# A change to a kernel

A Trainium2 kernel in raw Bass. Each change is traced through the code before it is run; then its result is given, and at the end why.

## The inputs

From the reference program:

~~~python
kernel_name = 'mk_macaron_d2_jaxref_r8_fcd4b0'
~~~

The reference program's inputs, by name, type and shape:

~~~text
L0_attn_x: float32 [16, 256, 128]
L0_attn_Wq: float32 [256, 128]
L0_attn_bq: float32 [256]
L0_attn_Wk: float32 [256, 128]
L0_attn_bk: float32 [256]
L0_attn_Wv: float32 [128, 128]
L0_attn_bv: float32 [128]
L0_attn_Wo: float32 [128, 128]
L0_attn_bo: float32 [128]
L0_attn_head_norm_w: float32 [16, 8]
L0_attn_lq1: float32 [16, 8]
L0_attn_lk1: float32 [16, 8]
L0_attn_lq2: float32 [16, 8]
L0_attn_lk2: float32 [16, 8]
L0_ffn_router_w: float32 [8, 128]
L0_ffn_experts_bias: float32 [8]
L0_ffn_w1: float32 [8, 128, 256]
L0_ffn_w3: float32 [8, 128, 256]
L0_ffn_w2: float32 [8, 256, 128]
L0_ffn_sw1: float32 [1, 128, 256]
L0_ffn_sw3: float32 [1, 128, 256]
L0_ffn_sw2: float32 [1, 256, 128]
L1_attn_q_w: float32 [128, 128]
L1_attn_k_w: float32 [128, 128]
L1_attn_v_w: float32 [128, 128]
L1_attn_o_w: float32 [128, 128]
L1_attn_cs_w1: float32 [32, 128]
L1_attn_cs_b1: float32 [32]
L1_attn_cs_w2: float32 [16, 32]
L1_attn_cs_b2: float32 [16]
L1_attn_decay_params: float32 [16, 8]
L1_ffn_ln_gamma: float32 [128]
L1_ffn_ln_beta: float32 [128]
L1_ffn_fc1_q: int32 [128, 512]
L1_ffn_fc1_scales: float32 [1, 512]
L1_ffn_fc1_bias: float32 [512]
L1_ffn_fc2_q: int32 [512, 128]
L1_ffn_fc2_scales: float32 [4, 128]
L1_ffn_fc2_bias: float32 [128]
~~~

## The kernel

This version passes the check below. Parts that the changes do not touch are left out, as marked.

~~~python
from contextlib import ExitStack
import numpy as np
import concourse.bass as bass
from concourse import mybir
F32 = mybir.dt.float32
F32R = mybir.dt.float32r
F16 = mybir.dt.float16
BF16 = mybir.dt.bfloat16
I32 = mybir.dt.int32
ALU = mybir.AluOpType
ACT = mybir.ActivationFunctionType
AX = mybir.AxisListType
P = 128
TG = 4
GN = TG * P
LN_EPS = 1e-5
REGION = 4096 + 256
PAD = 16
# ... lines 19 to 27 left out
        self.engine, self.sem, self.n = engine, sem, 0
# ... lines 29 to 33 left out
class Names:
# ... lines 35 to 41 left out
    def sem(self, name):
        sem = self.nc.alloc_semaphore(f"{self.prefix}_{name}")
        self.sems.append(sem)
        return sem
    def sb(self, name, shape, dt):
        return self.ctx.enter_context(self.nc.sbuf_tensor(f"{self.prefix}_{name}", shape, dt))
    def ps(self, name, shape, dt):
        return self.ctx.enter_context(self.nc.psum_tensor(f"{self.prefix}_{name}", shape, dt))
# ... lines 50 to 56 left out
        self.engine, self.sem, self.per_round = engine, sem, per_round
    def begin(self, g):
        self.g, self.k = g, 0
    def __call__(self, instruction, apart=None):
# ... lines 61 to 69 left out
class ExpertWeights:
    def __init__(self, nc, ctx, w, tiles):
# ... lines 72 to 75 left out
        nm = Names(nc, ctx, "exp")
# ... lines 77 to 84 left out
        self.earlier = nm.sb("earlier", [P, P], F16)
# ... lines 86 to 96 left out
        self.rows = nm.sb("rows", [P, 2, tiles], I32)
        self.gap = nm.sb("gap", [P, tiles], F32)
        self.router = nm.sb("router", [P, E], F32)
        self.before = nm.sb("before", [P, P], F32)
        self.consts_in = nm.sem("consts_in")
        rows = E * REGION + P * PAD + P
# ... lines 103 to 107 left out
    def load_consts(self, sp):
        w, E = self.w, self.region.shape[1]
        sp.dma_start(self.router[:], w["router_T"]).then_inc(self.consts_in, 16)
        sp.dma_start(self.rbias[:], w["router_bias"].broadcast_to([P, E])).then_inc(self.consts_in, 16)
        sp.dma_start(self.before[:], w["earlier"]).then_inc(self.consts_in, 16)
        sp.dma_start(self.region[:], w["region"].broadcast_to([P, E])).then_inc(self.consts_in, 16)
        sp.dma_start(self.slot_row[:], w["slot_row"].broadcast_to([P, SLOTS])).then_inc(self.consts_in, 16)
# ... lines 115 to 117 left out
def sorted_moe(nc, tag, x, ident, neghalf, made, ew, first_layer, fetched_here, x_in=None, later=None, deq=None, ahead=0):
# ... lines 119 to 143 left out
    at = {item: i for i, item in enumerate(items)}
# ... lines 145 to 163 left out
    with ExitStack() as ctx:
        nm = Names(nc, ctx, tag)
# ... lines 166 to 176 left out
        xT, run, rows, gap = ew.xT, ew.run, ew.rows, ew.gap
# ... lines 178 to 288 left out
        def _(sp):
# ... lines 290 to 321 left out
        def _(pool):
# ... lines 323 to 369 left out
        def _(a):
# ... lines 371 to 459 left out
        def _(dve):
# ... lines 461 to 502 left out
            def place_rows(b):
# ... lines 504 to 508 left out
                with nc.allow_low_precision(reason="whole numbers below 2**24"):
                    nc.vector.tensor_reduce(rows[:, :, tiles], placed[:, :, 0:n], op=ALU.add, axis=AX.X).then_inc(rows_ready, 1)
# ... lines 511 to 582 left out
            def dequantize():
                q1, q2, s1, s2, cols = later.q1, later.q2, later.s1, later.s2, later.cols
                dve.wait_ge(later.ffn_in, later.FFN_LOADS)
# ... lines 586 to 592 left out
                nc.vector.tensor_scalar(later.bias2[:], later.bias2[:], 0.25, None, ALU.mult)
# ... lines 594 to 597 left out
            def keep_gT(s):
                dve.wait_ge(gT_in_psum, s + 1)
                if s >= 2:
                    dve.wait_ge(u_ready, at["slot", s - 2] + 1)
# ... lines 602 to 662 left out
            if first_layer:
# ... lines 664 to 666 left out
                nc.vector.tensor_copy(pad_words[:, :, P + 1], ew.pad_of[:, E + 2:E + 3].broadcast_to([P, PAD])).then_inc(zeroed, 1)
                nc.vector.tensor_copy(ew.earlier[:], ew.before[:])
                nc.vector.tensor_copy(ew.ident_h[:], ident[:])
# ... lines 670 to 678 left out
            for g in range(0 if ahead else NG + 3):
# ... lines 680 to 700 left out
                if first_layer and g == 1:
                    split_down(slice(E, NE))
                if first_layer and g == NG:
                    split_down(slice(0, E))
# ... lines 705 to 731 left out
        def _(pe):
# ... lines 733 to 741 left out
            def router_product(g):
                pe.wait_ge(xT_ready, g - ahead + 1)
                if g > ahead:
                    pe.wait_ge(rows_ready, sum(end <= g for _, end in BATCHES))
                for t in range(TG):
                    cols = slice(t * P, (t + 1) * P)
# ... lines 748 to 752 left out
            def ranks(b):
# ... lines 754 to 758 left out
                nc.tensor.matmul(c_ps[:, b % 2, 0:n + 1].rearrange(flat), ew.earlier[:], either[:, b, 0:n + 1].rearrange(flat),
                                 start=True, stop=False, skip_group_check=True)
                for d in range(1, n + 1):
                    last = nc.tensor.matmul(c_ps[:, b % 2, d:n + 1].rearrange(flat), ew.ones[:], either[:, b, 0:n + 1 - d].rearrange(flat),
                                            start=False, stop=(d == n), skip_group_check=True)
                last.then_inc(ranks_in_psum, 1)
            def shared_up(g):
                for c in range(NC):
                    n = g * NC + c
                    for which, ps, done in ((0, g_ps, s_g), (1, u_ps, s_u)):
                        if n >= 2:
                            pe.wait_ge(s_act if which == 0 else s_h, n - 1)
                        cols = slice(c * P, (c + 1) * P)
# ... lines 772 to 774 left out
            def shared_down(g):
# ... lines 776 to 778 left out
                for t in range(TG):
                    n = 0
                    cols = slice(t * P, (t + 1) * P)
# ... lines 782 to 800 left out
            def expert_up(s):
                e = experts[s]
                i = at["slot", s]
# ... lines 804 to 815 left out
            def half_up(k):
                i = at["shared", k]
                g, rows_of = k * J // TG, slice(k * SLOT % GN, k * SLOT % GN + SLOT)
# ... lines 819 to 833 left out
            def half_down(k):
                i = at["shared", k]
                pe.wait_ge(lo_ready, i + 1)
                bank_read(i)
                for j in range(J):
                    n = 0
                    for c in range(NC):
                        cols = slice(c * SLOT + j * P, c * SLOT + (j + 1) * P)
# ... lines 842 to 846 left out
            def expert_down(s):
                e = experts.pop(s)
                i = at["slot", s]
                pe.wait_ge(lo_ready, i + 1)
                bank_read(i)
                for j in range(J):
                    n = 0
                    for c in range(NC):
                        cols = slice(c * SLOT + j * P, c * SLOT + (j + 1) * P)
# ... lines 856 to 895 left out
            def bias_product():
                pe.wait_ge(w1_ready, 1)
                for c in range(deq.NC):
                    last = nc.tensor.matmul(b_ps[:, c:c + 1], w1[:, c * P:(c + 1) * P], later.cols[:, 1:2], start=True, stop=True)
# ... lines 900 to 927 left out
class DiffWeights:
    def __init__(self, nc, ctx, w):
        self.w = w
        nm = Names(nc, ctx, "later")
        D, QKV = w["wqkv"].shape
        HD = w["rope_cos"].shape[2]
# ... lines 934 to 938 left out
        self.rope_cos = nm.sb("rope_cos", [P, 2, HD], F32)
        self.rope_sin = nm.sb("rope_sin", [P, 2, HD], F32)
        self.causal = nm.sb("causal", [P, P], F32)
        self.lam_in = nm.sb("lam_in", [P, *w["lam"].shape], F32)
        self.diff_in = nm.sem("diff_in")
    def load(self, sp):
        w = self.w
        sp.dma_start(self.wqkv[:], w["wqkv"]).then_inc(self.diff_in, 16)
        sp.dma_start(self.qkv_bias[:], w["qkv_bias"].broadcast_to(self.qkv_bias.shape)).then_inc(self.diff_in, 16)
        sp.dma_start(self.diff_wo[:], w["wo_T"]).then_inc(self.diff_in, 16)
        sp.dma_start(self.wo_bias[:], w["wo_bias"].broadcast_to([P, P])).then_inc(self.diff_in, 16)
# ... lines 950 to 952 left out
        sp.dma_start(self.causal[:], w["causal"]).then_inc(self.diff_in, 16)
        sp.dma_start(self.lam_in[:], w["lam"].unsqueeze(0).broadcast_to(self.lam_in.shape)).then_inc(self.diff_in, 16)
    DIFF_LOADS = 9 * 16
class LastWeights:
# ... lines 957 to 960 left out
        nm = Names(nc, ctx, "last")
# ... lines 962 to 975 left out
    def load(self, sp):
        w = self.w
        sp.dma_start(self.q1[:], w["fc1_q"]).then_inc(self.ffn_in, 16)
        sp.dma_start(self.s1[:], w["fc1_scales"].broadcast_to(self.s1.shape)).then_inc(self.ffn_in, 16)
        sp.dma_start(self.q2[:], w["fc2_q"].rearrange("(c p) d -> p c d", p=P)).then_inc(self.ffn_in, 16)
        sp.dma_start(self.s2[:], w["fc2_scales"].unsqueeze(0).broadcast_to(self.s2.shape)).then_inc(self.ffn_in, 16)
        sp.dma_start(self.cols[:], w["ffn1_cols"]).then_inc(self.ffn_in, 16)
        sp.dma_start(self.bias2[:], w["fc2_bias"].broadcast_to([P, P])).then_inc(self.ffn_in, 16)
# ... lines 984 to 987 left out
        sp.dma_start(self.lin_rows[:], w["rows"]).then_inc(self.lin_in, 16)
# ... lines 989 to 991 left out
class Dequantized:
    def __init__(self, nc, ctx, later):
        F = later.q1.shape[1]
        nm = Names(nc, ctx, "deq")
# ... lines 996 to 1000 left out
        self.bias2 = later.bias2
# ... lines 1002 to 1004 left out
def quantized_ffn(nc, tag, x, ident, neghalf, made, w, out_tiles=None, stored=None, ew=None):
# ... lines 1006 to 1008 left out
    with ExitStack() as ctx:
        nm = Names(nc, ctx, tag)
# ... lines 1011 to 1052 left out
        def _(sp):
# ... lines 1054 to 1060 left out
            for g in range(NG):
                sp.wait_ge(z_added, g + 1)
                tiles = slice(g * TG, (g + 1) * TG)
# ... lines 1064 to 1066 left out
        def _(pool):
# ... lines 1068 to 1073 left out
            def add_bias(g):
                pool.wait_ge(x_kept, g + 1)
                xs = x[:, g * TG:(g + 1) * TG]
                nc.gpsimd.tensor_tensor(xs, xs, w.bias2[:].unsqueeze(1).broadcast_to([P, TG, P]),
# ... lines 1078 to 1091 left out
        def _(a):
# ... lines 1093 to 1119 left out
        def _(dve):
# ... lines 1121 to 1205 left out
        def _(pe):
            def transpose_h(g):
# ... lines 1208 to 1210 left out
                for t in range(TG):
                    last = nc.tensor.transpose(t_ps[:, t * P:(t + 1) * P], hn[:, t], ident[:, :])
# ... lines 1213 to 1222 left out
            def down(g):
# ... lines 1224 to 1226 left out
                if ew:
                    nc.tensor.matmul(z_ps[:, g % 2].rearrange("p (t d) -> p t d", d=P), w.share[:],
                                     w.bias2_parts[:].unsqueeze(1).broadcast_to([P, TG, P]), start=True, stop=False, skip_group_check=True)
                for t in range(TG):
                    cols = slice(t * P, (t + 1) * P)
                    for c in range(NC):
                        last = nc.tensor.matmul(z_ps[:, g % 2, cols], y[:, g % 2, c, cols], w.w2[:, c],
                                                start=(c == 0 and not ew), stop=(c == NC - 1), skip_group_check=True)
# ... lines 1235 to 1244 left out
def diff_attention(nc, tag, x, ident, neghalf, made, later, ew, routed):
    HEADS, HD = 16, 8
    MAPS = 2 * HEADS
    CH = MAPS // 4
    S = 2 * P
    NB = (x.shape[1] - TG) // 2
    STEPS = 24
    HALF = 12
    LAG = 4
    RING = 6
    PAIRS = STEPS // 2
    QKV = 3 * MAPS * HD - MAPS * HD // 2
    QK = MAPS * HD
    PARTS = ((0, QK), (QK, QKV))
# ... lines 1259 to 1264 stand in the diff
        nm = Names(nc, ctx, tag)
        qkv_bias, wo_bias, head_w, lam_in = later.qkv_bias, later.wo_bias, later.head_w, later.lam_in
        rope_cos, rope_sin = later.rope_cos, later.rope_sin
# ... lines 1268 to 1276 stand in the diff
        stats = nm.sb("stats", [P, 2, 6], F32)
        mv = nm.sb("mv", [P, 2, 2], F32)
        var = nm.sb("var", [P, 2], F32)
        rstd = nm.sb("rstd", [P, 2], F32)
        xn = nm.sb("xn", [P, 2, P], F32)
        xT_hi = nm.sb("xT_hi", [P, S], F32R)
        xT_lo = nm.sb("xT_lo", [P, S], F32R)
        bias_rows = nm.sb("bias_rows", [2 * LO, QKV], F32R)
        wo_rows = nm.sb("wo_rows", [2 * LO, P], F32R)
        two_ones = nm.sb("two_ones", [2 * LO, P], F32R)
        v_new = nm.sb("v_new", [P, 2, HEADS, HD], F32)
        v = nm.sb("v", [P, 2, 2, HEADS, PACK], F32)
        by_cos = nm.sb("by_cos", [P, 2, 2 * MAPS, HD], F32)
        by_sin = nm.sb("by_sin", [P, 2, 2 * MAPS, HD], F32)
        rot = by_cos
        q_pack = nm.sb("q_pack", [P, 2, 2, MAPS, PACK], F16)
        k_pack = nm.sb("k_pack", [P, 2, MAPS, PACK], F16)
        qT = nm.sb("qT", [P, 2, CH, S], F16)
        qmT = nm.sb("qmT", [P, 2, CH, S], F16)
        kT = nm.sb("kT", [P, 2, CH, S], F16)
# ... lines 1297 to 1299 left out
        weighted = nm.sb("weighted", [P, 2, 2, HEADS // 2, 2, HD], F32)
        o = nm.sb("o", [P, 2, HEADS, HD], F32)
        osq = nm.sb("osq", [P, 2, HEADS, HD], F32)
        ms = nm.sb("ms", [P, 2, HEADS], F32)
        rms = nm.sb("rms", [P, 2, HEADS], F32)
        on = osq
        onT = nm.sb("onT", [P, S], F32)
        s_ps = nm.ps("s_ps", [P, 2, 512], F32)
# ... lines 1308 to 1336 left out
        packs_ready = nm.sem("packs_ready")
# ... lines 1338 to 1358 left out
        s_ready = nm.sem("s_ready")
# ... lines 1360 to 1362 left out
        st_ready = nm.sem("st_ready")
# ... lines 1364 to 1421 left out
        def _(sp):
            def turn(A, B, C, D, par):
# ... lines 1424 to 1435 left out
        def _(pool):
            def scale_of(b):
                pool.wait_ge(var_ready, b + 1)
                nc.gpsimd.tensor_tensor(rstd[:], var[:], neghalf[:, 0:2], ALU.pow).then_inc(rstd_ready, 1)
            def rms_of(b, half, j):
                if j == 0:
                    pool.wait_ge(ms_ready, b * 2 + half + 1)
                heads = slice(8 * half, 8 * half + 8)
                nc.gpsimd.tensor_tensor(rms[:, j, heads], ms[:, j, heads], neghalf[:, 0:8], ALU.pow).then_inc(rms_ready, 1)
            def keep_v(b, par):
                new = v_new[:].rearrange("p j h d -> p (j h) d")
                to = v[:, par].rearrange("p j h w -> p (j h) w")
                nc.gpsimd.tensor_copy(to[:, :, HD + 1:2 * HD + 1], new)
                nc.gpsimd.tensor_tensor(v[:, par, :, :, 0:HD], v_new[:],
                                        branch[:].unsqueeze(1).unsqueeze(3).broadcast_to([P, 2, HEADS, HD]), ALU.mult).then_inc(v_ready, 1)
# ... lines 1451 to 1456 stand in the diff
                    pool.wait_ge(rows_ready, g + 1)
                    pool.wait_ge(n_lo, g + 1)
                t, k = divmod(i, 2)
                nc.gpsimd.indirect_dma_start(
                    out=ew.xs, out_offset=bass.IndirectOffsetOnAxis(ap=ew.rows[:, k, g * TG + t:g * TG + t + 1], axis=0),
                    in_=ew.xh[:, g % 2, t], in_offset=None).then_inc(scattered[g % 2], 16)
            def turn(A, B, C, D, par):
                norms, routes, places, sends = groups(D)
                for u in range(STEPS):
                    if C is not None:
                        key, m0, n = unit(u)
# ... lines 1468 to 1476 left out
                    if A is not None:
                        if u == 14:
                            wait_apart(pool, pack_hi, A * 4 + 4, made)
                            nc.gpsimd.memset(q_pack[:, par, :, :, 3 * HD], 0.0)
                            for j in range(2):
                                last = nc.gpsimd.tensor_tensor(q_pack[:, par, j, :, HD:2 * HD], rot[:, j, 0:MAPS],
                                                               q_pack[:, par, j, :, 0:HD], ALU.subtract)
# ... lines 1484 to 1492 left out
                    if B is not None and u == 4:
# ... lines 1494 to 1498 left out
                        keep_v(B, 1 - par)
# ... lines 1500 to 1505 left out
        def _(a):
            def zeros(n):
                return neghalf[:, 0:1].broadcast_to([P, n])
            nc.scalar.activation(v[:].rearrange("p a b c d -> p (a b c d)"), zeros(4 * HEADS * PACK), ACT.Copy, scale=0.0).then_inc(packs_ready, 1)
# ... lines 1510 to 1517 left out
            def turn(A, B, C, D, par):
                norms, routes, places, sends = groups(D)
                for u in range(STEPS):
# ... lines 1521 to 1524 left out
                    if C is not None:
                        a.wait_ge(st_ready, C * STEPS + u + 1)
# ... lines 1527 to 1529 left out
                        if u == 1:
                            a.wait_ge(qmT_in_psum, C * 2 + 2)
                            nc.scalar.activation(qmT[:, par, :, 0:P], m16[1].rearrange("p (c q) -> p c q", q=P),
# ... lines 1533 to 1554 left out
                    if A is not None:
# ... lines 1556 to 1567 left out
                        if u in (12, 13):
                            j = u - 12
                            a.wait_ge(rot_ready, A * 2 + j + 1)
                            if j == 0:
                                if below(A, 1):
                                    a.wait_ge(packs_ready, 5)
# ... lines 1574 to 1577 left out
                            src = rot[:, j, 0:MAPS].unsqueeze(2).broadcast_to([P, MAPS, 2, HD])
                            dst = q_pack[:, par, j].rearrange("p m (r d) -> p m r d", d=2 * HD)[:, :, :, 0:HD]
                            nc.scalar.activation(dst, src, ACT.Copy).then_inc(pack_hi, 1)
                            src = rot[:, j, MAPS:].unsqueeze(2).broadcast_to([P, MAPS, 2, HD])
                            dst = k_pack[:, j, :, 0:2 * HD].rearrange("p m (r d) -> p m r d", d=HD)
                            nc.scalar.activation(dst, src, ACT.Copy).then_inc(pack_hi, 1)
                        if u == 15:
                            a.wait_ge(packT_in_psum, A * 4 + 1)
                            nc.scalar.activation(kT[:, par, 0:4], m16[0].rearrange("p (c q) -> p c q", q=S),
                                                 ACT.Copy).then_inc(packT_ready, 1)
                        if u in (20, 21):
                            j = u - 20
                            a.wait_ge(packT_in_psum, A * 4 + 2 + j)
                            nc.scalar.activation(qT[:, par, :, j * P:(j + 1) * P], m16[1 - j].rearrange("p (c q) -> p c q", q=P),
                                                 ACT.Copy).then_inc(packT_ready, 1)
                    if B is not None and u == 22:
                        a.wait_ge(qmT_in_psum, B * 2 + 1)
                        nc.scalar.activation(qmT[:, 1 - par, :, P:], m16[1].rearrange("p (c q) -> p c q", q=P),
                                             ACT.Copy).then_inc(qmT_ready, 1)
                    if A is not None and u == 23:
                        a.wait_ge(packT_in_psum, A * 4 + 4)
                        nc.scalar.activation(kT[:, par, 4:8], m16[0].rearrange("p (c q) -> p c q", q=S),
# ... lines 1600 to 1602 left out
        def _(dve):
            once = Steps(dve, once_own, 0)
            once.begin(0)
# ... lines 1606 to 1614 left out
                a_step(last)
                a_step.end()
                nc.vector.tensor_scalar(var[:], mv[:, :, 1], LN_EPS, None, ALU.add).then_inc(var_ready, 1)
            statistics(0)
            dve.wait_ge(later.diff_in, later.DIFF_LOADS)
            once(nc.vector.tensor_copy(wqkv_hi[:], later.wqkv[:]))
            nc.vector.tensor_tensor(wqkv_lo[:], later.wqkv[:], wqkv_hi[:].bitcast(F32), ALU.subtract)
            def prepare_bias():
                once(nc.vector.memset(two_ones[:].bitcast(F32), 0.0))
                nc.vector.memset(two_ones[0:1].bitcast(F32), 1.0)
                nc.vector.memset(two_ones[LO:LO + 1].bitcast(F32), 1.0)
                once(nc.vector.tensor_copy(bias_rows[:], qkv_bias[0:2 * LO]))
                nc.vector.tensor_tensor(bias_rows[LO:2 * LO], qkv_bias[LO:2 * LO], bias_rows[LO:2 * LO].bitcast(F32),
                                        ALU.subtract).then_inc(prepared, 1)
            def prepare_packs():
                nc.vector.memset(q_pack[:].bitcast(F32), 0.0).then_inc(packs_ready, 1)
                nc.vector.memset(k_pack[:].bitcast(F32), 0.0).then_inc(packs_ready, 1)
                once(nc.vector.tensor_tensor(lam_in[:, 0:2], lam_in[:, 0:2], lam_in[:, 2:4], ALU.mult))
# ... lines 1633 to 1640 stand in the diff
                if routed:
                    nc.vector.memset(going[:, :, 1:], 1.0)
                    nc.vector.memset(going[:, :, 0], 0.0)
                    nc.vector.memset(either[:], 0.0)
                    nc.vector.tensor_copy(ew.run[:], ew.region[:])
                dve.wait_ge(lam_exped, 1)
                once(nc.vector.tensor_tensor(branch[:], lam_exp[:, 1], lam_exp[:, 0], ALU.subtract))
                nc.vector.tensor_scalar(branch[:], branch[:], -LAMBDA_INIT, None, ALU.add).then_inc(prepared, 1)
            def add_fetched(A, i):
                if i == 0:
                    dve.wait_ge(fetched, A * 16)
                else:
# ... lines 1653 to 1657 left out
            def maxima(B, u, par):
                dve.wait_ge(s_ready, B * STEPS + u + 1)
                j, m0, n = score_unit(u)
                nc.vector.tensor_reduce(q_pack[:, par, j, m0:m0 + 4 * n - 3:4, 3 * HD], s_ps[:, u % 2].rearrange("p (m k) -> p m k", m=n),
                                        op=ALU.max, axis=AX.X, negate=True).then_inc(max_ready, 1)
            def weigh(b, half):
# ... lines 1664 to 1666 left out
                d_step(nc.vector.reciprocal(inv[:], m_ps[:].rearrange("p j (m w) -> p j m w", w=PACK)[:, :, :, HD]))
                cols = m_ps[:].rearrange("p j (h w) -> p (j h) w", w=2 * PACK)[:, :, HD + 1:2 * PACK - HD - 1]
                om = cols.rearrange("p a (r c) -> p a r c", r=2)[:, :, :, 0:HD]
                nc.vector.tensor_tensor(weighted[:, half].rearrange("p j h r d -> p (j h) r d"), om,
                                        inv[:].rearrange("p j (h r) -> p (j h) r", r=2).unsqueeze(3).broadcast_to([P, HEADS, 2, HD]),
                                        ALU.mult).then_inc(o_weighted, 1)
            def combine(b, half):
                dve.wait_ge(o_weighted, b * 2 + half + 1)
                heads = slice(8 * half, 8 * half + 8)
# ... lines 1676 to 1680 left out
                nc.vector.tensor_scalar(ms[:, :, heads], ms[:, :, heads], 1.0 / HD, RMS_EPS, ALU.mult, ALU.add).then_inc(ms_ready, 1)
            def rotate(A, j):
                hf = HD // 2
# ... lines 1684 to 1688 left out
                qk = m_ps[:, :, 0:QK].rearrange("p b (m d) -> p b m d", d=HD)
                cos = by_cos[:, j].rearrange("p (b m) d -> p b m d", b=2)
                sin = by_sin[:, j].rearrange("p (b m) d -> p b m d", b=2)
                nc.vector.tensor_tensor(cos, qk, rope_cos[:, j].unsqueeze(1).unsqueeze(1).broadcast_to([P, 2, MAPS, HD]), ALU.mult)
                for lo, hi in ((0, hf), (hf, 0)):
                    last = nc.vector.tensor_tensor(sin[:, :, :, lo:lo + hf], qk[:, :, :, hi:hi + hf],
                                                   rope_sin[:, j, lo:lo + hf].unsqueeze(1).unsqueeze(1).broadcast_to([P, 2, MAPS, hf]), ALU.mult)
# ... lines 1696 to 1721 left out
            def equals(k, values):
                own.settle()
                own.mark(nc.vector.tensor_tensor(equal[:], values[:], top[:, k].unsqueeze(2).broadcast_to([P, TG, E]), ALU.is_equal))
# ... lines 1725 to 1731 left out
            def take_logits(g):
                dve.wait_ge(logits_in_psum, g + 1)
                last = nc.vector.tensor_tensor(logits[:], r_ps, ew.rbias[:].unsqueeze(1).broadcast_to([P, TG, E]), ALU.add)
# ... lines 1735 to 1742 left out
            def mark_either(g):
# ... lines 1744 to 1746 left out
                own.mark(nc.vector.tensor_tensor(rest[:], chosen[:, 0], ew.region[:].unsqueeze(1).broadcast_to([P, TG, E]), ALU.mult))
            def take_ranks(g):
                dve.wait_ge(ranks_in_psum, g + 1)
                own.mark(nc.vector.tensor_tensor(base[:], c_ps[:, 0:TG], ew.run[:].unsqueeze(1).broadcast_to([P, TG, E]), ALU.add))
                own.settle()
                nc.vector.tensor_tensor(ew.run[:], ew.run[:], c_ps[:, TG], ALU.add).then_inc(ranks_taken, 1)
            def place_pairs(g):
                nc.vector.tensor_reduce(n_words[:, g % 2, :, 0], rest[:], op=ALU.add, axis=AX.X)
                dve.wait_ge(ranks_taken, g + 1)
                own.mark(nc.vector.tensor_tensor(placed[:], chosen[:], base[:].unsqueeze(1).broadcast_to([P, 2, TG, E]), ALU.mult))
            def number_rows(g):
                own.settle()
                with nc.allow_low_precision(reason="whole numbers below 2**24"):
                    nc.vector.tensor_reduce(ew.rows[:, :, g * TG:(g + 1) * TG], placed[:], op=ALU.add, axis=AX.X).then_inc(rows_ready, 1)
# ... lines 1761 to 1807 left out
            def turn(A, B, C, D, par):
                norms, routes, places, sends = groups(D)
                for u in range(STEPS):
                    if B is not None:
                        maxima(B, u, 1 - par)
# ... lines 1813 to 1827 left out
                    if D is not None:
                        if u == 11:
                            dve.wait_ge(rms_ready, D * 4 + 4)
                            nc.vector.tensor_tensor(on[:].rearrange("p j h d -> p (j h) d"), o[:].rearrange("p j h d -> p (j h) d"),
                                                    rms[:].rearrange("p j h -> p (j h)").unsqueeze(2).broadcast_to([P, 2 * HEADS, HD]),
# ... lines 1833 to 1838 left out
                    if A is not None:
# ... lines 1840 to 1859 left out
                        if u == 14:
                            dve.wait_ge(pack_hi, A * 4 + 4)
                            for j in range(2):
                                last = nc.vector.tensor_tensor(k_pack[:, j, :, 2 * HD:3 * HD], rot[:, j, MAPS:],
                                                               k_pack[:, j, :, 0:HD], ALU.subtract)
# ... lines 1865 to 1880 left out
            dve.wait_ge(x_added, NB)
        @block.tensor
        def _(pe):
            def products(B, C, u, par):
                if B is not None:
                    if below(B, 1) and u == 0:
                        pe.wait_ge(prepared, 3)
                    if not (below(B, 1) and u < 2):
                        pe.wait_ge(max_ready, B * STEPS + u - 1)
                    if u == 0:
                        pe.wait_ge(packT_ready, B * 4 + 3)
                    if u == 8:
# ... lines 1893 to 1904 stand in the diff
                    if u == 0:
                        pe.wait_ge(qmT_ready, C * 2 + 1)
                    if u == 4:
                        pe.wait_ge(qmT_ready, C * 2 + 2)
                    key, t0, tn = unit(u)
                    tw = 512 // tn
                def score(i):
# ... lines 1912 to 1933 stand in the diff
                if u == 0:
                    pe.wait_ge(v_ready, b + 1)
                    if not below(b, 1):
                        pe.wait_ge(oT_copied, b * 4)
                if u == HALF:
                    pe.wait_ge(oT_copied, b * 4 + 2)
                key = unit(u)[0]
                n = unit(u)[2]
                for part in ((1,) if key else (1, 0)):
                    for two in range(n // 2):
                        for w in (u, u + 1):
                            m0 = unit(w)[1]
                            pr = prob[:, w % RING].rearrange("p (m q) -> p m q", m=n)
                            for i in (2 * two, 2 * two + 1):
                                m = m0 + 4 * i
                                c, r = divmod(m % 16, 4)
                                rows = slice(64 * (r % 2) + 32 * (c % 2), 64 * (r % 2) + 32 * (c % 2) + 32)
                                col = r // 2 * S + part * P
                                src = pr[:, i, 0:P] if key else pr[:, i, part * P:(part + 1) * P]
                                last = nc.tensor.matmul(ot_ps[rows, c // 2, col:col + P], v[:, par, key, m // 8 * 4 + r], src,
                                                        start=bool(key) and r < 2, stop=not key, skip_group_check=True)
# ... lines 1955 to 1968 left out
            def router_product(g):
                pe.wait_ge(n_xT_ready, g + 1)
                for t in range(TG):
                    cols = slice(t * P, (t + 1) * P)
# ... lines 1973 to 1975 left out
            def ranks(g):
                pe.wait_ge(either_ready, g + 1)
                flat = "p t e -> p (t e)"
                nc.tensor.matmul(c_ps.rearrange(flat), ew.earlier[:], either[:].rearrange(flat), start=True, stop=False, skip_group_check=True)
                for d in range(1, TG + 1):
                    last = nc.tensor.matmul(c_ps[:, d:].rearrange(flat), ew.ones[:], either[:, 0:TG + 1 - d].rearrange(flat),
                                            start=False, stop=(d == TG), skip_group_check=True)
                last.then_inc(ranks_in_psum, 1)
            def turn(A, B, C, D, par):
                norms, routes, places, sends = groups(D)
                for u in range(STEPS):
                    if u == 0:
                        products(B, None, u, par)
                    if C is not None:
                        if u == 0:
                            pe.wait_ge(max_ready, (C + 1) * STEPS)
                            pe.wait_ge(qmT_ready, C * 2 + 1)
                            for c in range(CH):
                                last = nc.tensor.transpose(m16[1][:, c * P:(c + 1) * P],
                                                           q_pack[:, par, 0, 4 * c:4 * c + 4].rearrange("p m e -> p (m e)"), ident_h[:])
                            last.then_inc(qmT_in_psum, 1)
                    products(B if u else None, C, u, par)
                    if u % 2 == 0 and u >= LAG and C is not None:
                        values(C, (u - LAG) // 2, par)
                    if u % 2 == 0 and u < LAG and D is not None:
                        values(D, (STEPS - LAG + u) // 2, 1 - par)
                    if u == 1 and A is not None:
# ... lines 2003 to 2005 left out
                        for j in range(2):
                            last = nc.tensor.transpose(m_ps[:, 0, j * P:(j + 1) * P], xn[:, j], ident[:])
# ... lines 2008 to 2020 left out
                    if (u == 5 and D is not None) or (u == 17 and C is not None):
# ... lines 2022 to 2044 left out
                        for j in range(2):
                            for c in range(4):
                                last = nc.tensor.transpose(m_ps[:, j, c * P:(c + 1) * P],
                                                           oT[:, c // 2, (c % 2) * S + j * P:(c % 2) * S + (j + 1) * P], ident[:])
# ... lines 2049 to 2068 left out
                    if u == 13 and D is not None:
# ... lines 2070 to 2072 left out
                        for j in range(2):
                            last = nc.tensor.transpose(m_ps[:, 0, j * P:(j + 1) * P], on[:, j].rearrange("p h d -> p (h d)"), ident[:])
# ... lines 2075 to 2094 left out
                    if A is not None and u in (15, 22):
# ... lines 2096 to 2104 left out
                        for c in range(4):
                            for j in range(2):
                                last = nc.tensor.transpose(m16[0][:, c * S + j * P:c * S + (j + 1) * P],
                                                           k_pack[:, j, 4 * (h4 + c):4 * (h4 + c) + 4].rearrange("p m e -> p (m e)"), ident_h[:])
                        last.then_inc(packT_in_psum, 1)
                    if A is not None and u in (19, 20):
# ... lines 2111 to 2116 left out
                        for c in range(CH):
                            last = nc.tensor.transpose(m16[1 - j][:, c * P:(c + 1) * P],
                                                       q_pack[:, par, j, 4 * c:4 * c + 4].rearrange("p m e -> p (m e)"), ident_h[:])
                        last.then_inc(packT_in_psum, 1)
                    if B is not None and u == 21:
# ... lines 2122 to 2126 left out
                        for c in range(CH):
                            last = nc.tensor.transpose(m16[1][:, c * P:(c + 1) * P],
                                                       q_pack[:, 1 - par, 1, 4 * c:4 * c + 4].rearrange("p m e -> p (m e)"), ident_h[:])
                        last.then_inc(qmT_in_psum, 1)
            turns(pe, turn)
def linear_attention(nc, tag, x, ident, neghalf, made, later):
    NF = later.lin_wo.shape[1]
    CS = later.lin_c.shape[1]
    NG = x.shape[1] // TG - 1
    S = 2 * P
# ... lines 2137 to 2141 left out
    with ExitStack() as ctx:
        nm = Names(nc, ctx, tag)
        w_in, c_in, wo, cs2, b1, rows = later.lin_w, later.lin_c, later.lin_wo, later.lin_cs2, later.lin_b1, later.lin_rows
# ... lines 2145 to 2162 left out
        kT = nm.sb("kT", [P, 2, GN], F32)
# ... lines 2164 to 2210 left out
        def _(pool):
# ... lines 2212 to 2214 left out
            def outer(g, b, f):
# ... lines 2216 to 2218 left out
                nc.gpsimd.tensor_tensor(kv[:, f % RING], v_sb[:, (f // 2) % 2], kT[:, b], ALU.mult).then_inc(kv_pool, 1)
# ... lines 2220 to 2234 left out
        def _(a):
            a.wait_ge(later.lin_in, later.LIN_LOADS)
            nc.scalar.activation(tbase[:], rows[:, 1:2], ACT.Tanh, scale=0.5).then_inc(base_ready, 1)
# ... lines 2238 to 2260 left out
            def copy_kq(g, b, which):
                a.wait_ge(kq_in_psum, g * 2 + which + 1)
                nc.scalar.activation((kT, qT)[which][:, b], tkq_ps[:], ACT.Copy).then_inc(kq_ready, 1)
# ... lines 2264 to 2294 left out
        def _(dve):
            once = Steps(dve, once_own, 0)
            once.begin(0)
# ... lines 2298 to 2321 left out
            dve.wait_ge(later.lin_in, later.LIN_LOADS)
            once(nc.vector.tensor_copy(w_hi[:], w_in[:]))
            once(nc.vector.tensor_tensor(w_lo[:], w_in[:], w_hi[:].bitcast(F32), ALU.subtract))
            once(nc.vector.tensor_copy(c_hi[:], c_in[:]))
            once(nc.vector.tensor_tensor(c_lo[:], c_in[:], c_hi[:].bitcast(F32), ALU.subtract))
            dve.wait_ge(base_ready, 1)
            once(nc.vector.tensor_scalar(tbase[:], tbase[:], 0.5, 0.5, ALU.mult, ALU.add))
            once(nc.vector.tensor_scalar(lam_scale[:], tbase[:], 0.1, None, ALU.mult))
            once(nc.vector.tensor_scalar(lam_shift[:], tbase[:], 1.1, None, ALU.mult))
            nc.vector.tensor_scalar(half_b2[:], rows[:, 0:1], 0.5, None, ALU.mult).then_inc(prepared, 1)
# ... lines 2332 to 2334 left out
            def outer(g, b, f):
# ... lines 2336 to 2338 left out
                nc.vector.tensor_tensor(kv[:, f % RING], v_ps[:, 0], kT[:, b], ALU.mult).then_inc(kv_dve, 1)
# ... lines 2340 to 2378 left out
        def _(pe):
            def transpose_x(g):
# ... lines 2381 to 2383 left out
                for t in range(TG):
                    last = nc.tensor.transpose(tkq_ps[:, t * P:(t + 1) * P], xn[:, t], ident[:])
# ... lines 2386 to 2406 left out
            def output(g, b, f):
# ... lines 2408 to 2410 left out
                for t in range(TG):
                    last = nc.tensor.matmul(o_ps[:, b, t * P:(t + 1) * P], y[:, f % RING, t * P:(t + 1) * P], wo[:, f],
                                            start=(f == 0 and t == 0), stop=(f == NF - 1), skip_group_check=True)
# ... lines 2414 to 2439 left out
def build(nc, phases, x_d, const, ins, out_d):
    T = x_d.shape[0] * x_d.shape[1] // P
    NG = T // TG
    with ExitStack() as ctx:
        nm = Names(nc, ctx, "all")
        x = nm.sb("x", [P, T + TG, P], F32)
        ident = nm.sb("ident", [P, P], F32)
# ... lines 2447 to 2451 left out
        later = DiffWeights(nc, ctx, ins)
        experts = ExpertWeights(nc, ctx, ins, T)
        x_in = [nm.sem(f"x_in{q}") for q in range(4)]
        with nc.Block() as block:
            @block.sync
            def _(sp):
                sp.dma_start(ident[:], const["ident"]).then_inc(experts.consts_in, 16)
                for q in range(4):
                    tiles = slice(q * T // 4, (q + 1) * T // 4)
# ... lines 2461 to 2463 left out
                if "a" not in phases:
# ... lines 2465 to 2467 left out
                    later.load(sp)
            @block.vector
            def _(dve):
# ... lines 2471 to 2473 left out
        if "a" in phases:
            sorted_moe(nc, "moe0", x, ident, neghalf, made, experts, True, 1 if "b" in phases else T // TG, x_in, later)
        routed = NG - 1 if "a" in phases and "b" in phases and "c" in phases else 0
        if "b" in phases:
            diff_attention(nc, "diff", x, ident, neghalf, made, later, experts if "a" in phases else None, routed)
        last = LastWeights(nc, ctx, ins)
        dequantized = Dequantized(nc, ctx, last)
        if "c" in phases:
            sorted_moe(nc, "moe1", x, ident, neghalf, made, experts, "a" not in phases, ADDED if "d" in phases else T // TG, None, last,
                       dequantized, routed)
        else:
            with nc.Block() as block:
                @block.sync
                def _(sp):
                    last.load(sp)
        if "d" in phases:
            quantized_ffn(nc, "ffn0", x, ident, neghalf, made, dequantized, None, None, experts)
        if "e" in phases:
            linear_attention(nc, "lin", x, ident, neghalf, made, last)
        if "f" in phases:
            quantized_ffn(nc, "ffn1", x, ident, neghalf, made, dequantized, out_tiles, stored)
        else:
            with nc.Block() as block:
                @block.sync
                def _(sp):
# ... lines 2499 to 2501 left out
def layout(inputs):
# ... lines 2503 to 2505 left out
    d["ident"] = np.eye(P, dtype=np.float32)
# ... lines 2507 to 2518 left out
    HD = a["L0_attn_head_norm_w"].shape[1]
    def by_branch(w):
        return w.reshape(-1, 4, 2, HD, *w.shape[1:]).swapaxes(1, 2).reshape(w.shape)
# ... lines 2522 to 2533 left out
    d["causal"] = np.triu(np.full((P, P), -1e30, np.float32), 1)
# ... lines 2535 to 2541 left out
    d["rows"] = np.stack([np.repeat(a["L1_attn_cs_b2"], E1), a["L1_attn_decay_params"].reshape(-1)], axis=1)
# ... lines 2543 to 2550 left out
def program(nc, arrays, phases="abcdef"):
    ins = {k: nc.dram_tensor(f"in_{k}", v.shape, mybir.dt.from_np(v.dtype), kind="ExternalInput").ap()
# ... lines 2553 to 2563 left out
~~~

## The check

Each version is built for the chip and then run in the instruction-level simulator with its race detector on. The run must end, and the outputs must be finite and agree with the reference within bounds. A version can fail by a data race, a semaphore race, a deadlock, NaN or inf, wrong values, a read of memory that it has not written, or a refusal by the build. The simulator fills memory that was never written with NaN and refuses most reads of bytes that still belong to an earlier tile. The race detector takes semaphore waits and drains, with what follows from them, as order. Queue order serves between TensorE's matmuls and transposes, except in the row-tile case below; on another engine it does not order a compute instruction's write after an earlier compute instruction's read, whatever the distance. It also counts as data races, when nothing orders them, two engines on one PSUM bank and 32-partition quadrant, reads included; two matmuls from different row tiles of one tiling mode into one bank and quadrant; and two Pool instructions in which different Q7 cores both read or both write the same 16 partitions, the cores being counted from each operand's start partition. A wait on an engine's compute instruction covers its earlier compute instructions. Most reads of SBUF or PSUM bytes last written under another tensor's name are refused, padding included.

## Change 1, to the kernel above

~~~diff
--- before.py
+++ after.py
@@ -1259,6 +1259,7 @@
     LO = 32
     SCALE = HD ** -0.5
     PACK = 32
+    FAR = 60000.0
     RMS_EPS = 1e-6
     SEND_AT = {0: (10, 13, 16, 18, 19, 20, 22, 23), 4: (5, 16, 18, 20)}
     with ExitStack() as ctx:
@@ -1268,9 +1269,9 @@
         wqkv_hi = nm.sb("wqkv_hi", [P, QKV], F32R)
         wqkv_lo = nm.sb("wqkv_lo", [P, QKV], F32R)
         wo = nm.sb("wo", [P, P], F32)
-        ident_bf = nm.sb("ident_bf", [P, P], BF16)
+        own_block = nm.sb("own_block", [P, 4, P], BF16)
         ident_h = nm.sb("ident_h", [P, P], F16)
-        mask = nm.sb("mask", [P, 4, P], BF16)
+        triangle = nm.sb("triangle", [P, 4, 32], BF16)
         branch = nm.sb("branch", [P, HEADS], F32)
         lam_sum = nm.sb("lam_sum", [P, 2, HEADS], F32)
         lam_exp = nm.sb("lam_exp", [P, 2, HEADS], F32)
@@ -1451,6 +1452,14 @@
             scale_of(0)
             pool.wait_ge(packs_ready, 3)
             nc.gpsimd.memset(v[:, :, :, :, HD:HD + 1].rearrange("p a b c d -> p (a b c) d"), 1.0).then_inc(packs_ready, 1)
+            for b in range(4):
+                rows = slice(32 * b, 32 * b + 32)
+                for j in range(2):
+                    at = 3 * HD + 1 + 3 * j
+                    if b:
+                        nc.gpsimd.memset(k_pack[rows, j, :, at:at + b], FAR)
+                    if b < 3:
+                        nc.gpsimd.memset(q_pack[rows, :, j, :, at + b:at + 3], -FAR)
             nc.gpsimd.memset(k_pack[:, :, :, 3 * HD:3 * HD + 1].rearrange("p a b c -> p (a b) c"), 1.0).then_inc(packs_ready, 1)
             def scatter(g, i):
                 if i == 0:
@@ -1633,8 +1642,12 @@
                 nc.vector.tensor_reduce(lam_sum[:], lam_in[:, 0:2], op=ALU.add, axis=AX.X).then_inc(lam_summed, 1)
                 nc.vector.tensor_copy(ident_h[:], ident[:]).then_inc(prepared, 1)
             def prepare_branch():
-                nc.vector.tensor_copy(ident_bf[:], ident[:])
-                nc.vector.tensor_copy(mask[:], later.causal[:].unsqueeze(1).broadcast_to([P, 4, P]))
+                once(nc.vector.memset(own_block[:], 0.0))
+                for r in range(4):
+                    rows = slice(32 * r, 32 * r + 32)
+                    for b in range(4):
+                        nc.vector.tensor_copy(own_block[rows, b, 32 * b:32 * b + 32], ident[rows, rows])
+                    nc.vector.tensor_copy(triangle[rows], later.causal[rows, rows].unsqueeze(1).broadcast_to([32, 4, 32]))
                 nc.vector.tensor_scalar(wo[:], later.diff_wo[:], head_w[:, 0:1], 1.0 - LAMBDA_INIT, ALU.mult, ALU.mult)
                 once(nc.vector.tensor_copy(wo_rows[:], wo_bias[0:2 * LO]))
                 nc.vector.tensor_tensor(wo_rows[LO:2 * LO], wo_bias[LO:2 * LO], wo_rows[LO:2 * LO].bitcast(F32), ALU.subtract)
@@ -1893,12 +1906,6 @@
                         pe.wait_ge(packT_ready, B * 4 + 4)
                     j, s0, sn = score_unit(u)
                     sw = 512 // sn
-                    if j:
-                        nc.tensor.matmul(s_ps[:, u % 2].rearrange("p (m k) -> p m k", k=P)[:, 1::2], ident_bf[:], mask[:, 0:2], start=True,
-                                         stop=False, skip_group_check=True)
-                    else:
-                        nc.tensor.matmul(s_ps[:, u % 2], ident_bf[:], mask[:].rearrange("p a b -> p (a b)"), start=True, stop=False,
-                                         skip_group_check=True)
                 if C is not None:
                     if not (below(C, 1) and u < 2):
                         pe.wait_ge(exp_ready, C * STEPS + u - 1)
@@ -1912,22 +1919,29 @@
                     c, r = divmod(s0 + 4 * i, 4)
                     rows = slice(32 * r, 32 * r + 32)
                     return nc.tensor.matmul(s_ps[:, u % 2, i * sw:(i + 1) * sw], qT[rows, 1 - par, c, j * P:(j + 1) * P],
-                                            kT[rows, 1 - par, c, 0:sw], start=False, stop=True, skip_group_check=True), rows
+                                            kT[rows, 1 - par, c, 0:sw], start=i == 0, stop=False, skip_group_check=True), rows
                 def score_T(i):
                     c, r = divmod(t0 + 4 * i, 4)
                     rows = slice(32 * r, 32 * r + 32)
                     q0 = P if key else 0
                     return nc.tensor.matmul(st_ps[:, u % 2, i * tw:(i + 1) * tw], kT[rows, par, c, key * P:(key + 1) * P],
                                             qmT[rows, par, c, q0:q0 + tw], start=True, stop=True)
+                def triangles(rows):
+                    out = s_ps[:, u % 2].rearrange("p (m k) -> p m k", m=sn)
+                    for b in range(4):
+                        k0 = sw - P + 32 * b
+                        last = nc.tensor.matmul(out[:, :, k0:k0 + 32], own_block[rows, b], triangle[rows, 0:sn], start=False, stop=(b == 3),
+                                                skip_group_check=True)
+                    return last
                 for quarter in range(4):
                     if B is not None and quarter * sn % 4 == 0:
-                        last, rows = score(quarter * sn // 4)
+                        _, rows = score(quarter * sn // 4)
                     if C is not None and quarter * tn % 4 == 0:
-                        last_T = score_T(quarter * tn // 4)
+                        last = score_T(quarter * tn // 4)
+                        if quarter * tn // 4 == tn - 1:
+                            last.then_inc(st_ready, 1)
                 if B is not None:
-                    last.then_inc(s_ready, 1)
-                if C is not None:
-                    last_T.then_inc(st_ready, 1)
+                    triangles(rows).then_inc(s_ready, 1)
             def values(b, pair, par):
                 u = 2 * pair
                 pe.wait_ge(prob_ready, b * STEPS + u + 2)
~~~

### Trace

1. The hunks in order.
- H1: adds `FAR = 60000.0`.
- H2: drops `ident_bf` and `mask`; adds SBUF `own_block` [128,4,128] BF16 and `triangle` [128,4,32] BF16.
- H3 (Pool): adds memsets of +FAR into `k_pack` and -FAR into `q_pack`, columns 25 to 30, on 32-partition slices, between two `packs_ready` increments.
- H4 (DVE, `prepare_branch`): zeroes `own_block`, copies `ident[rows, rows]` into it, and copies `causal[rows, rows]` into `triangle`.
- H5 (PE): removes the mask matmul that opened `s_ps[:, u % 2]` with `start=True`. No wait goes with it.
- H6 (PE): `score` takes `start=i == 0, stop=False`; `triangles` adds four matmuls into `s_ps`; `s_ready` moves to the last of them; `st_ready` moves inside the loop.

2. Space and values. `own_block` is 1024 B per partition, `triangle` 256 B; the removed pair was 256 B + 1024 B, so the total is unchanged. Does FAR fit F16? The limit is 65504, so it does. FAR × -FAR = -3.6e9, at most three terms, is finite in fp32; -1e30 is finite in BF16.

3. H3 indices. HD = 8, so `at` = 25 for j=0 and 28 for j=1; the highest column is 30, inside PACK = 32. For j=0: b=0 writes q 25:28, no k; b=1 writes k 25:26, q 26:28; b=3 writes k 25:28, no q. A key in block kb holds FAR in slots below kb, a query in block qb holds -FAR in slots from qb up. The product is nonzero exactly when qb < kb, the block part of the causal mask. Tile j=1 uses slots 28 to 30, so query tile 1 against key tile 0 gets zero.

4. H3 against other engines. `pool.wait_ge(packs_ready, 3)` follows the ACT zeroing of `v` and both DVE memsets of the packs; Pool's own increments come only after that wait, so the value 3 has one meaning. The last memset (column 24 of `k_pack`) brings the count to 5, and a wait on it covers the earlier Pool instructions. ACT has `a.wait_ge(packs_ready, 5)` before its first pack write, and the PE transposes follow that through `pack_hi`; the transposes' own waits (lines 2096 to 2104, 2111 to 2116) are left out. Later writers touch q columns 0:8, 16:24, 8:16, 24 and k columns 0:24, so 25 to 30 keep their values.

5. H3 against its Pool neighbours. The check counts two Pool instructions in which different Q7 cores both write the same 16 partitions, cores counted from each operand's start partition. The memsets are GpSimd instructions with no wait between them.
- The preceding `nc.gpsimd.memset(v[:, :, :, :, HD:HD + 1]...` starts at partition 0: partitions 32 to 47 belong to core 2.
- b=0: `q_pack[0:32]` starts at 0, cores 0 and 1 on partitions 0 to 31, the same assignment as a full-height write.
- b=1: `k_pack[32:64, j, :, 25:26]` starts at 32, so by the stated count partitions 32 to 47 go to core 0 and 48 to 63 to core 1.
- b=2 and b=3: partitions 64 to 95 and 96 to 127 also go to cores 0 and 1, where a full-height instruction uses cores 4 to 7.
- The closing `nc.gpsimd.memset(k_pack[:, :, :, 3 * HD:3 * HD + 1]...` starts at 0 and writes partitions 32 to 47 of `k_pack` with core 2.

6. Is anything between those writes? The `v` memset carries `.then_inc(packs_ready, 1)`, but Pool does not wait for 4 before the loop. The FAR memsets carry no increment, and no wait or drain stands before the closing memset. The Trainium skill, GPSIMD Engine Reference, warns that consecutive Pool instructions are no barrier between Q7 cores, since each core starts the next instruction once its own share is done. The bytes differ (column 25 against 24), but the rule speaks of the same 16 partitions, not the same bytes. So the pair (`v` memset, b=1 memset) and the pair (b=1 memset, closing `k_pack` memset, same tensor) are unordered writes by different cores to partitions 32 to 47. That is a data race under the stated rule, in the prologue of `diff_attention`, whatever the schedule.

7. H4 writes. `once(nc.vector.memset(own_block[:], 0.0))` precedes the 16 copies; the body of `Steps` is left out, and the printed use before dependent reads shows it as the ordering device. The copies hit disjoint regions: rows 32r, block b, columns 32b to 32b+32. Input and output both start at partition 32r, one SBUF input each. `triangle` is written on all four quadrants. `later.causal` lies behind `dve.wait_ge(later.diff_in, later.DIFF_LOADS)`. The final `tensor_scalar(branch...)` increments `prepared` for the third time and PE has `pe.wait_ge(prepared, 3)`, which covers the earlier DVE writes.

8. H5 and H6, written bits. The first write to `s_ps[:, u % 2]` is now `score(0)` with `start=True`, still behind `pe.wait_ge(max_ready, B * STEPS + u - 1)`, which says the DVE read of step u-2 is done. The Trainium skill, PSUM — Partial Sum Buffer, states that such a matmul clears the bits of the whole bank on the quadrants written, and a later one without the flag overwrites where bits are clear. With sn = 4, sw = 128: i = 1, 2, 3 overwrite columns 128:256, 256:384, 384:512. With sn = 2, sw = 256: i = 1 overwrites 256:512. Every column is then written, so `triangles` accumulates.

9. `triangles` values. For sn=4, k0 = 0, 32, 64, 96; for sn=2, k0 = 128 to 224, the diagonal tile. `own_block[rows, b]` is [32,128], sending contraction row i to output partition 32b+i and zero elsewhere; `triangle[rows, 0:sn]` is [32, sn, 32], matching `out[:, :, k0:k0 + 32]`. Query 32b+i gets causal[i, k] on its own key block, which completes the mask of step 3.

10. Row tiles. r = (s0 + 4i) mod 4 is the same for all i, and `triangles(rows)` reuses it, so all writes to the bank within a step come from one row tile and queue order serves. Across steps u and u+2 the chain `s_ready`, `max_ready` orders them. `score_T` writes `st_ps`, another tensor.

11. Counts. `s_ready` rises once per step on the last triangle matmul. `st_ready` rises when quarter·tn//4 = tn-1: quarter 3 for tn=4, quarter 2 for tn=2, once each. In the transposed scores the new -3.6e9 falls on entries with qb < kb; the ACT and Pool lines that exponentiate and mask them (1527 to 1529, 1468 to 1476) are left out. No printed line produces inf.

12. Weighing. Semaphore counts, PSUM flags, shapes and mask values close. The one fault found is step 6: Pool memsets starting at partitions 32, 64 and 96 sit without wait next to full-height Pool memsets, one on the same tensor `k_pack`. It comes before any changed PE instruction runs. The doubt is whether the rule is applied to disjoint columns; as worded it goes by partitions. The forecast is a data race.

Verdict before the run: it fails with a data race (chance of passing: 30 in 100).

### Result

The version failed with a data race.

~~~text
RaceCondition: Serialization hazard (Pool instruction with Q7 core 2 writing SBUF partitions 32-47 then Pool instruction with Q7 core 0 writing SBUF partitions 32-47): the earlier instruction is Pool instruction #160 and engine Pool is only synchronized with Pool instructions through #159 when the current instruction issues; two Q7 cores both reading, or both writing, the same 16 SBUF partitions at the same time can corrupt data and hang the Pool engine (seen on trn2 hardware). Make the Pool engine wait for the earlier instruction's completion before it issues the current one.
Earlier instruction:
I-7024 :  PL Memset wait:S[diff_packs_ready]>=3 out=[dt.float32@diff_v_set+8:[[2048, 128], [32, 64]]] mode=Const constant=1065353216  update:S[diff_packs_ready]++1
Current instruction:
I-7027 :  PL Memset out=[dt.float16@diff_k_pack_set+65561:[[2048, 32], [32, 32]]] mode=Const constant=31571 
~~~

## Trying a fix

Step 6 found this pair. I-7024, Pool #160, is the `v` memset, core 2 on partitions 32-47; I-7027 is the b=1, j=0 `k_pack` memset (65561 = 32 × 2048 + 25), core 0. Waits are needed on both sides of the FAR loop.

~~~diff
--- before.py
+++ after.py
@@ -1452,5 +1452,7 @@
             scale_of(0)
             pool.wait_ge(packs_ready, 3)
+            nc.gpsimd.memset(k_pack[:, :, :, 3 * HD:3 * HD + 1].rearrange("p a b c -> p (a b) c"), 1.0)
             nc.gpsimd.memset(v[:, :, :, :, HD:HD + 1].rearrange("p a b c d -> p (a b c) d"), 1.0).then_inc(packs_ready, 1)
+            pool.wait_ge(packs_ready, 4)
             for b in range(4):
                 rows = slice(32 * b, 32 * b + 32)
@@ -1458,8 +1460,9 @@
                     at = 3 * HD + 1 + 3 * j
                     if b:
-                        nc.gpsimd.memset(k_pack[rows, j, :, at:at + b], FAR)
+                        last = nc.gpsimd.memset(k_pack[rows, j, :, at:at + b], FAR)
                     if b < 3:
                         nc.gpsimd.memset(q_pack[rows, :, j, :, at + b:at + 3], -FAR)
-            nc.gpsimd.memset(k_pack[:, :, :, 3 * HD:3 * HD + 1].rearrange("p a b c -> p (a b) c"), 1.0).then_inc(packs_ready, 1)
+            last.then_inc(packs_ready, 1)
+            pool.wait_ge(packs_ready, 5)
             def scatter(g, i):
                 if i == 0:
~~~

Both full-height memsets now finish before the wait for 4, and the wait for 5 covers every FAR memset before later Pool work. The total stays 5, so the wait on ACT keeps its meaning. Within the loop no partition changes core. The self-waits need no later Pool instruction, so they cannot deadlock. What remains is a second fault hidden by the first, in left-out readers of `packs_ready` or in the new PSUM sequence. Chance of passing: 81 in 100.

The patched version passed the check.

The run confirms that the race is gone and that no second fault showed; the patched version was not run on a chip. The patch cures the fault and keeps the whole change. It gives up the overlap of the FAR memsets with the Pool memset before them and with later Pool work. The move of the column-24 memset and the two waits were tested together, so the wait for 5 is not proven needed by a run.

## Why change 1 failed

The rule comes from the check and the message: two Pool instructions in which different Q7 cores both read or both write the same 16 partitions need a wait between them, cores counted from each operand's start partition, whatever the tensor or column. Here both write. Before the change, the two neighbouring memsets both started at partition 0, so each partition kept its core.

The message reports corruption and hangs seen on trn2, so harm is likely (not run on a chip).

The trace in hindsight. Step 6 decided it, on the core count of step 5. The result settles the doubt of step 12: the rule goes by partitions, even across `v` and `k_pack`. The second pair of step 6, b=1 memset against the closing `k_pack` memset, was not reported; the patched version moves that memset ahead of the loop, and the wait for 4 keeps the FAR memsets after it. Steps 4, 7 and 11 rested on left-out lines: the transposes' waits, the body of `Steps`, the exponent and mask lines.

To carry over. When a change adds or moves Pool compute instructions and their operands or those of the Pool instructions around them start at different partitions, count the Q7 cores of each from its operand's start partition. Where different cores both read or both write the same 16 partitions, look for a wait that orders the two instructions, even if the tensors and columns differ.
